# A change to a kernel

A Trainium2 kernel in raw Bass. Each change is traced through the code before it is run; then its result is given, and at the end why.

## The inputs

From the reference program:

~~~python
kernel_name = 'mk_macaron_d1_jaxref_r8_90a7e0'
_drawn_inputs = setup_inputs
def setup_inputs(seed: int=0):
    np.random.seed(seed)
    _w = jnp.asarray
    def _L0_attn_setup():
        import jax, jax.numpy as jnp
        import numpy as np
        N_HEAD = 16
        EPS = 1e-05
        ROPE_BASE = 10000.0
        key = jax.random.key(seed)
        ks = jax.random.split(key, 6)
        B, T, C = (2, 256, 128)
        s = 0.02
        return {'x': jax.random.normal(ks[0], (B, T, C), dtype=jnp.float32), 'wq': jax.random.normal(ks[1], (C, C), dtype=jnp.float32) * s, 'wk': jax.random.normal(ks[2], (C, C), dtype=jnp.float32) * s, 'wv': jax.random.normal(ks[3], (C, C), dtype=jnp.float32) * s, 'wproj': jax.random.normal(ks[4], (C, C), dtype=jnp.float32) * s, 'g_rms': jnp.ones((C // N_HEAD,), dtype=jnp.float32)}
    _L0_attn_in = _L0_attn_setup()
    def _L0_ffn_setup():
        import jax, jax.numpy as jnp
        import numpy as np
        D_MODEL, D_FF, N_EXP = (128, 512, 8)
        key = jax.random.key(seed)
        ks = jax.random.split(key, 8)
        s = lambda fan_in: 1.0 / np.sqrt(fan_in)
        x = jax.random.normal(ks[0], (4, 256, D_MODEL), dtype=jnp.float32)
        Wr = jax.random.uniform(ks[1], (N_EXP, D_MODEL), jnp.float32, -s(D_MODEL), s(D_MODEL))
        br = jax.random.uniform(ks[2], (N_EXP,), jnp.float32, -s(D_MODEL), s(D_MODEL))
        W1 = jax.random.uniform(ks[3], (N_EXP, D_FF, D_MODEL), jnp.float32, -s(D_MODEL), s(D_MODEL))
        b1 = jax.random.uniform(ks[4], (N_EXP, D_FF), jnp.float32, -s(D_MODEL), s(D_MODEL))
        W2 = jax.random.uniform(ks[5], (N_EXP, D_MODEL, D_FF), jnp.float32, -s(D_FF), s(D_FF))
        b2 = jax.random.uniform(ks[6], (N_EXP, D_MODEL), jnp.float32, -s(D_FF), s(D_FF))
        return {'x': x, 'Wr': Wr, 'br': br, 'W1': W1, 'b1': b1, 'W2': W2, 'b2': b2}
    _L0_ffn_in = _L0_ffn_setup()
    _d = {'L0_attn_x': _L0_attn_in['x'], 'L0_attn_wq': _L0_attn_in['wq'], 'L0_attn_wk': _L0_attn_in['wk'], 'L0_attn_wv': _L0_attn_in['wv'], 'L0_attn_wproj': _L0_attn_in['wproj'], 'L0_attn_g_rms': _L0_attn_in['g_rms'], 'L0_ffn_Wr': _L0_ffn_in['Wr'], 'L0_ffn_br': _L0_ffn_in['br'], 'L0_ffn_W1': _L0_ffn_in['W1'], 'L0_ffn_b1': _L0_ffn_in['b1'], 'L0_ffn_W2': _L0_ffn_in['W2'], 'L0_ffn_b2': _L0_ffn_in['b2']}
    _x0 = _d['L0_attn_x']
    _d['L0_attn_x'] = jax.random.normal(jax.random.fold_in(jax.random.key(seed), 1), (16, 256, 128), dtype=_x0.dtype)
    del _x0
    return _d
def setup_inputs(seed=0):
    import zlib
    import numpy as np
    out = dict(_drawn_inputs(seed))
    spreads = {'L0_attn_g_rms': (1.0, 0.6)}
    factors = {'L0_attn_wq': 6.196, 'L0_attn_wk': 8.0, 'L0_attn_wv': 5.443, 'L0_attn_wproj': 5.307}
    for name, (base, spread) in spreads.items():
        noise = np.random.default_rng([zlib.crc32(name.encode()), seed]).standard_normal(out[name].shape)
        drawn = base * np.exp(spread * noise) if base else spread * noise
        out[name] = jnp.asarray(drawn.astype(out[name].dtype))
    for name, factor in factors.items():
        out[name] = (out[name] * factor).astype(out[name].dtype)
    return out
~~~

## The kernel

This version passes the check below. Parts that the changes do not touch are left out, as marked.

~~~python
import concourse.bass as bass
from concourse import mybir
from contextlib import ExitStack
import numpy as np
P = 128
SEQ_TILES = 2
N_SEQ = 16
N_TILES = N_SEQ * SEQ_TILES
T = SEQ_TILES * P
N_HEAD = 16
HD = P // N_HEAD
N_EXP = 8
# ... lines 13 to 16 left out
N_PAIR = N_TILES // 2
# ... lines 18 to 23 left out
R_WS = 3
# ... lines 25 to 29 left out
R_V = 5
# ... lines 31 to 33 left out
GROUPS = (8, 16, N_TILES)
SINGLE, SECOND = GROUPS[0] + N_EXP - 1, GROUPS[1] + N_EXP - 1
# ... lines 36 to 49 left out
COPY_TILE = {SINGLE + 2: 0, SECOND + 3: 1}
# ... lines 51 to 58 left out
CAP = N_TILES * P + P
R_X2 = 15
ROUTE_LOTS = ((0, 12), (12, 20), (20, 26), (26, 32))
LAST_LOT = len(ROUTE_LOTS) - 1
# ... lines 63 to 92 stand in the diff
GATHER_STEP = [0, 1, 2, 3, 4, 5, 6, 9, 10, 13, 14, 17, 18, 21, 22, 25]
def program(nc, x, wqkvT, wpT, g_rms, wrT, br, w1T, b1, w2T, b2,
            ident, before, ones, expert_rank, tile_start, rope_cos, rope_sin, out):
    F32, F32R, I32, BF16 = mybir.dt.float32, mybir.dt.float32r, mybir.dt.int32, mybir.dt.bfloat16
    ALU, ACT, AX = mybir.AluOpType, mybir.ActivationFunctionType, mybir.AxisListType.X
    ds = bass.ds
    rows = nc.dram_tensor("rows", [N_TILES * P, ROW_STEP], F32).ap()
    slots = nc.dram_tensor("slots", [N_EXP * CAP + P, ROW], F32).ap()
    mid = nc.dram_tensor("mid", [S_TILES * P, P], F32).ap()
    mid_first = nc.dram_tensor("mid_first", [SINGLE * P, P], F32).ap()
    mid_second = nc.dram_tensor("mid_second", [SECOND * P, P], F32).ap()
# ... lines 104 to 106 left out
    with ctx:
        def sb(name, shape, dt=F32):
            return ctx.enter_context(nc.sbuf_tensor(name, shape, dt))
        def pb(name, shape=(P, 512), dt=F32):
            return ctx.enter_context(nc.psum_tensor(name, list(shape), dt))
        def sem(name):
            return ctx.enter_context(nc.semaphore(name))
# ... lines 114 to 129 left out
        I = sb("I", [P, P])
        Before = sb("Before", [P, P])
        Ahead = sb("Ahead", [P, P], BF16)
        Ones = sb("Ones", [P, P], BF16)
# ... lines 134 to 136 left out
        Start = sb("Start", [P, S_TILES])
        Region = sb("Region", [P, N_EXP])
# ... lines 139 to 158 left out
        Base = sb("Base", [P, N_EXP])
        Pad = sb("Pad", [P, N_EXP])
        PadI = sb("PadI", [P, N_EXP], I32)
        End = sb("End", [P, N_EXP])
# ... lines 163 to 170 left out
        ExpC = sb("ExpC", [P, S_TILES, N_EXP])
        ExpF = sb("ExpF", [P, S_TILES])
        ExpI = sb("ExpI", [P, S_TILES], I32)
        Exp2I = sb("Exp2I", [P, S_TILES], I32)
        OffF = sb("OffF", [P, S_TILES])
        OffI = sb("OffI", [P, S_TILES], I32)
        Counts = sb("Counts", [P, N_EXP])
        SentI = sb("SentI", [P, N_EXP], I32)
        Gap = sb("Gap", [P, N_EXP])
        Done = sb("Done", [P, N_EXP + 1])
        Taken = sb("Taken", [P, N_EXP])
        Run = sb("Run", [P, len(ROUTE_LOTS), N_EXP], BF16)
# ... lines 183 to 203 left out
        Ws = sb("Ws", [P, R_WS, D_FF])
# ... lines 205 to 213 left out
        Rr = sb("Rr", [P, 2, SEQ_TILES * 2 * N_HEAD])
        Rot = sb("Rot", [P, 2, 2, SEQ_TILES, P])
# ... lines 216 to 222 stand in the diff
        NmaxT = sb("NmaxT", [P, 2, T], F32R)
        YuT = sb("YuT", [P, N_GRP, T])
# ... lines 225 to 230 left out
        PS = pb("PS", [P, 8, 512])
# ... lines 232 to 261 left out
        sent_ready = sem("sent_ready")
        lot_out = [sem(f"lot_out{i}") for i in range(len(ROUTE_LOTS))]
# ... lines 264 to 267 left out
        offs_ready = sem("offs_ready")
# ... lines 269 to 274 left out
        slots_ready = sem("slots_ready")
# ... lines 276 to 303 left out
        emptied6 = sem("emptied6")
        filled7 = sem("filled7")
# ... lines 306 to 312 left out
        rot_ready = sem("rot_ready")
        rn_ready = sem("rn_ready")
# ... lines 315 to 320 stand in the diff
        exp_ready = sem("exp_ready")
        rden_ready = sem("rden_ready")
# ... lines 323 to 329 left out
        LOT_ROWS = [slice(a, b) for a, b in ROUTE_LOTS]
# ... lines 331 to 334 left out
        def lot_total(i):
            a, b = ROUTE_LOTS[i]
            return by_tile(SeenE, LOT_ROWS[i])[:, b - a - 1, :]
# ... lines 338 to 366 left out
        def use(bank, *key):
            used[bank] += 1
            where[key] = bank, used[bank]
        def late(n):
            return 0 <= n and group(n + QKT_LEAD)
        for n in range(FIRST, END):
            swap = late(n) and n % 2 == 0
            if group(n - 1) and n % 2 == 0:
                use(6, "yu", n // 2 - 1)
            for what, lead in (("yb", -5), ("nmaxT", 2), ("proj", -8)):
                if seq(n, lead) >= 0:
                    use(6 if swap else 7, what, seq(n, lead))
            if seq(n, -7) >= 0 or seq(n, 17) >= 0:
                use(7, "turn", n)
            if group(n + QKT_LEAD) and n < 0:
                use(7, "qkT", n + QKT_LEAD)
# ... lines 383 to 391 stand in the diff
            return FILLED[where[key][0]], where[key][1]
        def emptied(*key):
            return EMPTIED[where[key][0]], where[key][1]
        def free(*key):
            return EMPTIED[where[key][0]], where[key][1] - 1
        def qkT_bank(m):
            return 7 if m < QKT_LEAD else max_bank(m - 1, 0)
        def qkT_turned(m):
            return filled("qkT", m) if m < QKT_LEAD else (qkT_ps, m - QKT_LEAD + 1)
        def qkT_copied(m):
            return emptied("qkT", m) if m < QKT_LEAD else (qkT_ready, m - QKT_LEAD + 1)
# ... lines 403 to 410 stand in the diff
            return 6 + n % 2 if n < SINGLE else 1 if n < S_TILES else (1, 6)[n % 2]
        def tile_expert(k, t):
            return (Exp2I if k and t >= FIRST_FULL else ExpI)[0:1, t:t + 1]
# ... lines 414 to 426 left out
        def _(sp):
# ... lines 428 to 447 left out
            def maxima_rows(b):
                sp.wait_ge(*emptied("nmaxT", b))
# ... lines 450 to 452 left out
            def late_loads():
# ... lines 454 to 461 left out
                sp.dma_start(slots[N_EXP * CAP:N_EXP * CAP + P, :], Sent[:]).then_inc(sent_out, 16)
            for s in range(S_TILES):
# ... lines 464 to 466 left out
                if s in COPY_TILE:
                    tiles, whole, more = ((SINGLE, mid_first, mid_second), (SECOND, mid_second, mid))[COPY_TILE[s]]
                    for u in range(R_YS):
                        sp.wait_ge(y_kept[u], 16 * count(0, tiles - 1, u))
                    if COPY_TILE[s]:
                        sp.wait_ge(copied, 16)
                    sp.dma_start(more[0:tiles * P, :], whole).then_inc(copied, 16)
# ... lines 474 to 489 left out
            def lot_stored(i):
                sp.wait_ge(lot_out[i], 16 * (ROUTE_LOTS[i][1] - ROUTE_LOTS[i][0]))
            sp.wait_ge(offs_ready, 1)
# ... lines 493 to 496 left out
            sp.wait_ge(offs_ready, 2)
# ... lines 498 to 500 left out
            sp.wait_ge(sent_ready, 1)
# ... lines 502 to 504 left out
            sp.wait_ge(offs_ready, 3)
# ... lines 506 to 516 left out
        def _(pool):
# ... lines 518 to 525 left out
            nc.gpsimd.iota(Region[:], [[CAP, N_EXP]], channel_multiplier=0, allow_small_or_imprecise_dtypes=True).then_inc(const_done, 1)
# ... lines 527 to 534 left out
            nc.gpsimd.memset(Ones[:], 1.0).then_inc(const_done, 1)
            nc.gpsimd.memset(Ranks32[:, 0, :], float(N_TILES)).then_inc(const_done, 1)
# ... lines 537 to 544 left out
            nc.gpsimd.tensor_copy(Ahead[:], Before[:]).then_inc(after_ready, 1)
            pool.wait_ge(after_ready, 1)
            nc.gpsimd.tensor_tensor(After, NotBefore, I[:], ALU.subtract).then_inc(after_ready, 1)
            pauses = [0]
            def pause(columns=PAUSE):
                if pauses[0]:
                    pool.wait_ge(paused, pauses[0])
                nc.gpsimd.memset(Unread[:, 0:columns], 0.0).then_inc(paused, 1)
                pauses[0] += 1
            def gather(t):
# ... lines 555 to 561 left out
                pause()
            def stored(tiles):
                for u in range(R_YS):
                    pool.wait_ge(y_kept[u], 16 * count(0, tiles - 1, u))
            def place(i, j):
                if j == ROUTE_LOTS[i][0]:
                    pool.wait_ge(lot_ready, i + 1)
                pool.indirect_dma_start(
# ... lines 570 to 576 stand in the diff
                pool.indirect_dma_start(
# ... lines 578 to 585 stand in the diff
                    X[:, j, :], None, whole,
                    bass.IndirectOffsetOnAxis(ap=SlotI[:, j:j + 1], axis=0),
                    bounds_check=tiles * P - 1, oob_is_err=False).then_inc(mid_in[lot(j)], 16)
                pause()
            pool_norms = list(range(POOL_LOTS, N_LOT + 1)) + [N_LOT + 1 + i for i in (*POOL_NORM_AT.values(), LAST_LOT)]
            pool_logits = [*POOL_LOGITS_AT.values(), LAST_LOT]
            def lot_layernorm(i):
# ... lines 593 to 599 left out
                pt(Dm[:, r], St[:, r, 1], St[:, r, 4], ALU.subtract)
# ... lines 601 to 610 left out
            def rope(b, tt):
                u = b % 2
                pool.wait_ge(*emptied(f"qkv{tt}", b))
# ... lines 614 to 654 left out
            def lot_logits(i):
# ... lines 656 to 659 left out
                pool.wait_ge(*emptied("proj", r.stop // SEQ_TILES - 1))
# ... lines 661 to 671 left out
                lot_link(nc.gpsimd.tensor_tensor(Half[:, r, 0:2], Half[:, r, 0:2], Half[:, r, 2:4], op))
                lot_link(nc.gpsimd.tensor_tensor(into[:, r], Half[:, r, 0], Half[:, r, 1], op))
# ... lines 674 to 680 stand in the diff
                nc.gpsimd.tensor_copy(SlotI[:, r], SlotF[:, r]).then_inc(lot_ready, 1)
            def step(n):
# ... lines 683 to 741 left out
        def _(pe):
# ... lines 743 to 760 left out
            def totals():
# ... lines 762 to 764 left out
                nc.tensor.matmul(PS[:, 3, 0:2 * N_EXP], Ones[:], Seen[:, GROUPS[0] - 1:GROUPS[1]:GROUPS[1] - GROUPS[0], :], start=True, stop=True)
                nc.tensor.matmul(PS[:, 3, 2 * N_EXP:3 * N_EXP], Ones[:], every, start=True, stop=True)
                nc.tensor.matmul(PS[:, 3, 3 * N_EXP:4 * N_EXP], Ahead[:], first, start=True, stop=True)
                for at, ahead, own in ((4, first, second), (5, second, every)):
                    nc.tensor.matmul(PS[:, 3, at * N_EXP:(at + 1) * N_EXP], After, ahead, start=True, stop=False)
# ... lines 770 to 783 stand in the diff
                for j in range(N_TILES):
                    if j % COL_TILES == 0:
# ... lines 786 to 790 left out
            def experts(k):
# ... lines 792 to 827 left out
                def begin():
                    pe.wait_ge(slots_ready, k + 1)
# ... lines 830 to 833 left out
                def run():
                    for t in range(1 if k else 0, S_TILES + 1):
                        if k and t - 1 in TABLES:
                            pe.wait_ge(slots_ready, TABLES[t - 1])
# ... lines 838 to 864 left out
            def project_qkv(b, tt):
                if tt == 0:
                    pe.wait_ge(*emptied("turn", N_GRP * b - 17))
                pe.wait_ge(*free(f"qkv{tt}", b))
                nc.tensor.matmul(PS[:, bank_of(f"qkv{tt}", b), 0:3 * P + N_EXP], XnT[:, b % 2, tt * P:(tt + 1) * P], Wqkv[:],
                                 start=True, stop=True).then_inc(filled(f"qkv{tt}", b)[0], 1)
            def qk_transpose(m):
# ... lines 872 to 878 left out
                else:
                    pe.wait_ge(*free("qkT", m))
# ... lines 881 to 904 left out
            def max_transpose(b):
# ... lines 906 to 908 left out
                last.then_inc(filled("nmaxT", b)[0], 1)
# ... lines 910 to 932 left out
            def values(m):
# ... lines 934 to 936 left out
                if m % 2 == 0:
                    pe.wait_ge(*free("yu", m // 2))
                weights = Vg[:, b % R_V].rearrange("p t k c -> p t (k c)")
# ... lines 940 to 946 left out
            def y_transpose(b):
                pe.wait_ge(*emptied("yu", 2 * b + 1))
# ... lines 949 to 952 left out
                last.then_inc(filled("yb", b)[0], 1)
            def turn(n):
# ... lines 955 to 957 left out
                if b >= 0:
                    pe.wait_ge(*emptied("yb", b))
# ... lines 960 to 966 left out
            def project(b):
                pe.wait_ge(*emptied("turn", N_GRP * b + 7))
# ... lines 969 to 971 left out
                last.then_inc(filled("proj", b)[0], 1)
# ... lines 973 to 981 left out
            def small(n):
                for key in (("yb", seq(n, -5)), ("nmaxT", seq(n, 2)), ("proj", seq(n, -8)), ("turn", n)):
                    if key in where:
                        pe.wait_ge(*free(*key))
                        break
                if n in FILL_MAXIMA:
                    fill_const(FILL_MAXIMA[n], bank_of("nmaxT", seq(n, 2)))
# ... lines 989 to 994 left out
                if ("turn", n) in where:
                    turn(n)
# ... lines 997 to 1004 stand in the diff
                    max_scores(n + MAX_LEAD, 0)
                if n == TAIL - 1:
# ... lines 1007 to 1009 left out
                    small(n)
                if n == TAIL - 1:
# ... lines 1012 to 1017 stand in the diff
                    pe.wait_ge(*emptied("qkv1", 3))
                    fill_const(FILL_START, 6)
# ... lines 1020 to 1027 left out
                if late(n):
# ... lines 1029 to 1049 left out
            for i, bank in enumerate(B2_BANKS):
                nc.tensor.matmul(PS[:, bank, :], Unit[0:1, :], B2row[:, i * D_FF:(i + 1) * D_FF], start=True, stop=True).then_inc(b2_ps, 1)
# ... lines 1052 to 1066 left out
        def _(act):
# ... lines 1068 to 1087 left out
            def experts(k):
                K0 = k * S_TILES
                def x_evacuate(t):
                    n = K0 + t
                    act.wait_ge(xsT_ps, n + 1)
                    if n >= 2:
                        act.wait_ge(h_ps, n - 1)
                    copy(XsT[:, n % 2, :], PS[:, xt_bank(n), 0:P]).then_inc(xsT_ready, 1)
# ... lines 1096 to 1105 left out
                def w_copy(t):
                    n = K0 + t
                    e = act.value_load(tile_expert(k, t), min_val=0, max_val=N_EXP - 1)
                    if n >= R_WS:
                        act.wait_ge(h_ps, n - R_WS + 1)
                    copy(Ws[:, n % R_WS, :], W1[:, ds(e * D_FF, D_FF)]).then_inc(ws_ready, 1)
                    if k:
                        if t >= R_BS:
                            act.wait_ge(hA_ready, n - R_BS + 1)
                            act.wait_ge(hB_ready, relus(n - R_BS + 1))
                        copy(Bs[:, bias(n), :], B1T[:, ds(e * FC, FC)]).then_inc(bs_ready, 1)
# ... lines 1117 to 1126 stand in the diff
                            x_evacuate(t + 1)
                        relu(t)
                        if k and t == LAST["inverse"]:
                            inverse_deviation(N_LOT + len(ROUTE_LOTS))
                        if not first and t + 1 < S_TILES:
                            x_evacuate(t + 1)
                        if t + R_WS < S_TILES:
                            if k and t == 0:
                                act.wait_ge(ws_ready, K0 + R_WS)
                                act.wait_ge(bs_ready, K0 + R_WS)
                            if k and t + R_WS in TABLES:
                                act.wait_ge(slots_ready, TABLES[t + R_WS])
                            w_copy(t + R_WS)
# ... lines 1140 to 1162 left out
            def yu_copy(j):
                b = j // 2
                act.wait_ge(*filled("yu", j))
                if b >= 2:
                    act.wait_ge(*filled("yb", b - 2))
                copy(YuT[:, j % N_GRP, :], PS[:, 6, 0:T]).then_inc(emptied6, 1)
            def max_copy(b):
                act.wait_ge(*filled("nmaxT", b))
                if b >= 2:
                    act.wait_ge(score_ps, 2 * N_GRP * (b - 1))
                nc.scalar.activation(NmaxT[:, b % 2, :], PS[:, bank_of("nmaxT", b), 0:T], ACT.Copy, bias=-1.0, scale=-1.0).then_inc(emptied("nmaxT", b)[0], 1)
            def turn_copy(n):
                b, c = seq(n, -7), seq(n, 17)
                act.wait_ge(*filled("turn", n))
                if b >= 0:
                    last = copy(YnT[:], PS[:, 7, 0:T])
                if c >= 0:
                    if c >= 2:
                        act.wait_ge(*filled("qkv1", c - 2))
                    last = copy(XnT[:, c % 2, 0:T], PS[:, 7, T:2 * T])
                last.then_inc(emptied7, 1)
            def qkv_square(b, tt):
                act.wait_ge(*filled(f"qkv{tt}", b))
# ... lines 1186 to 1189 left out
            def qkv_copy(b, tt):
                if b >= 2:
                    act.wait_ge(rot_ready, 2 * (b - 2) + 2)
                if b >= R_V:
                    act.wait_ge(*filled("yu", 2 * (b - R_V) + 1))
                copy(QkRaw[:, b % 2, tt, :], PS[:, bank_of(f"qkv{tt}", b), 0:2 * P + N_EXP])
                copy(Vg[:, b % R_V, tt, :, 0:GH * 32].rearrange("p k (h r) -> p k h r", r=32)[:, :, :, 0:HD],
                     PS[:, bank_of(f"qkv{tt}", b), 2 * P + N_EXP:3 * P + N_EXP].rearrange("p (k h d) -> p k h d", k=N_GRP, d=HD)).then_inc(emptied(f"qkv{tt}", b)[0], 1)
# ... lines 1198 to 1220 left out
            def small_copy(n):
                if seq(n, 2) >= 0:
                    max_copy(seq(n, 2))
                if ("turn", n) in where:
                    turn_copy(n)
# ... lines 1226 to 1232 left out
            def step(n):
                if group(n):
# ... lines 1235 to 1246 stand in the diff
                    qkT_copy(n + QKT_LEAD)
                if late(n):
                    first_copy(n)
                    second_square(n)
                    small_copy(n)
# ... lines 1252 to 1255 left out
                if not late(n):
# ... lines 1257 to 1286 left out
        def _(dve):
            def link(ins):
                links[0] += 1
                ins.then_inc(step_done, 1)
                dve.wait_ge(step_done, links[0])
            links = [0]
            tt_, ts_ = nc.vector.tensor_tensor, nc.vector.tensor_scalar
# ... lines 1294 to 1306 left out
            def variance(i):
# ... lines 1308 to 1312 left out
                ts_(Var[:, r], Var[:, r], 1.0 / P, EPS, ALU.mult, ALU.add).then_inc(ln_var, 1)
# ... lines 1314 to 1329 left out
            def settled():
                dve.wait_ge(step_done, links[0])
            def mark(ins):
                links[0] += 1
                ins.then_inc(step_done, 1)
# ... lines 1335 to 1381 left out
            def lot_ties(i):
                r = LOT_ROWS[i]
                settled()
                mark(tt_(Lg[:, r], by_tile(HotE, r), ranks(r), ALU.mult))
            def lot_pick(i):
                r = LOT_ROWS[i]
                settled()
                mark(nc.vector.tensor_reduce(Mx[:, r], Lg[:, r], AX, ALU.max))
                settled()
                mark(tt_(by_tile(HotE, r), ranks(r), over_experts(Mx, r), ALU.is_equal))
            def lot_seen(i):
                settled()
                mark(seen(LOT_ROWS[i]))
                settled()
                if i == 0:
                    run = nc.vector.tensor_copy(Run[:, 0, :], lot_total(i))
                else:
# ... lines 1399 to 1411 stand in the diff
                link(ts_(Gap[:], Pad[:], -1.0, float(CAP), ALU.mult, ALU.add))
                tile_experts(0, FIRST_FULL, ExpI).then_inc(slots_ready, 1)
                dve.wait_ge(slots_ready, 2)
                tile_offsets(0, FIRST_FULL)
                nc.vector.tensor_copy(OffI[:, 0:FIRST_FULL], OffF[:, 0:FIRST_FULL]).then_inc(offs_ready, 1)
                nc.vector.memset(Done[:, N_EXP:N_EXP + 1], 0.0)
                link(ts_(End[:], End[:], float(FIRST_FULL * P), None, ALU.min))
                nc.vector.tensor_copy(Done[:, 0:1], End[:, 0:1])
                link(tt_(Done[:, 1:N_EXP], End[:, 1:N_EXP], End[:, 0:N_EXP - 1], ALU.subtract))
            def more_tiles():
                whole_tiles(Counts[:], False)
                tt_(Gap[:], Done[:, 1:N_EXP + 1], Done[:, 0:N_EXP], ALU.subtract)
# ... lines 1424 to 1460 stand in the diff
                    half = slice(r * N_TILES // 2, (r + 1) * N_TILES // 2)
                    dve.wait_ge(logits_ps, r + 1)
# ... lines 1463 to 1497 left out
                wide = [P, N_PAIR, S_TILES, 2]
                tt_(AtTile[:], Tile[:].unsqueeze(1).to_broadcast(wide), pairs(DivF[:]).to_broadcast(wide), ALU.is_equal).then_inc(at_tile, 1)
                dve.wait_ge(at_tile, 1)
                tt_(Ids[:, :, 0, :, :], AtTile[:], pairs(FromEnd[:]).to_broadcast(wide), ALU.mult).then_inc(ids_ready, 1)
# ... lines 1502 to 1508 left out
                wide = [P, S_TILES, len(GROUPS) * N_EXP]
# ... lines 1510 to 1514 left out
                ts_(ExpI[:], ExpI[:], N_EXP - 1, None, ALU.bitwise_and).then_inc(slots_ready, 1)
                dve.wait_ge(slots_ready, 1)
                dve.wait_ge(b1_ready, 1)
                dve.wait_ge(b2_ready, 1)
            def experts(k):
# ... lines 1520 to 1529 left out
                def number(t):
                    if k and t in TABLES:
                        dve.wait_ge(slots_ready, TABLES[t])
# ... lines 1533 to 1561 left out
                def weights():
                    for t in range(R_WS):
                        n, e = K0 + t, number(t)
                        nc.vector.tensor_copy(Ws[:, n % R_WS, :], W1[:, ds(e * D_FF, D_FF)]).then_inc(ws_ready, 1)
                        nc.vector.tensor_copy(Bs[:, bias(n), :], B1T[:, ds(e * FC, FC)]).then_inc(bs_ready, 1)
# ... lines 1567 to 1570 left out
                def run():
                    for t in range(S_TILES + 1):
                        if not k and tail(t):
                            maxima(t - TAIL_TILE, 0)
                        elif t < S_TILES:
                            relu(t)
# ... lines 1577 to 1595 stand in the diff
                        if k:
                            if t > 1:
# ... lines 1598 to 1617 left out
            def rope_tables():
# ... lines 1619 to 1623 left out
                for qk in range(2):
                    scale = HD ** -0.5 if qk == 0 else 1.0
                    for a, c in ((0, half), (half, 0)):
                        wide = [P, SEQ_TILES, half]
# ... lines 1628 to 1635 left out
            def xn(b):
                dve.wait_ge(ln_rstd, lot(SEQ_TILES * b) + 1)
                if b >= 2:
                    dve.wait_ge(*filled("turn", N_GRP * (b - 2) - 17))
# ... lines 1640 to 1644 left out
            def rope(b, tt):
                u = b % 2
                dve.wait_ge(*emptied(f"qkv{tt}", b))
# ... lines 1648 to 1667 left out
            def sums(b):
                u = b % 2
                dve.wait_ge(*emptied("qkv1", b))
                if b >= 2:
                    dve.wait_ge(rr_ready, b - 1)
                nc.vector.tensor_reduce(Ss[:, u], Sq[:, u].rearrange("p q t (h d) -> p (q t h) d", d=HD),
                                        AX, ALU.add).then_inc(ss_ready, 1)
# ... lines 1675 to 1690 left out
            def maxima(m, pair):
                b, g = divmod(m, N_GRP)
                dve.wait_ge(smax_ps, 2 * m + pair + 1)
                if b >= 2:
                    dve.wait_ge(*filled("nmaxT", b - 2))
                at = 64 * pair + g
                nc.vector.tensor_reduce(Smax[:, b % 2, :, at:at + 33:32].rearrange("p t h -> p h t"),
                                        PS[:, max_bank(m, pair):max_bank(m, pair) + 2, :].rearrange("p h (t s) -> p h t s", s=T),
                                        AX, ALU.max).then_inc(smax_ready, 1)
            def y_normalise(b):
                dve.wait_ge(*filled("yb", b))
# ... lines 1702 to 1704 left out
                if b >= 1:
                    dve.wait_ge(*filled("turn", N_GRP * (b - 1) + 7))
# ... lines 1707 to 1709 left out
            def residual(b):
                dve.wait_ge(*filled("proj", b))
                xs = X[:, SEQ_TILES * b:SEQ_TILES * (b + 1), :]
                ps = PS[:, bank_of("proj", b), 0:SEQ_TILES * (P + N_EXP)].rearrange("p (t d) -> p t d", d=P + N_EXP)
# ... lines 1714 to 1716 left out
                tt_(lg, ps[:, :, P:P + N_EXP], lg, ALU.add).then_inc(emptied("proj", b)[0], 1)
            def residual_stats(b):
                dve.wait_ge(*emptied("proj", b))
                stats(slice(SEQ_TILES * b, SEQ_TILES * b + SEQ_TILES), stats_done)
            def small_take(n):
                if seq(n, -5) >= 0:
                    y_normalise(seq(n, -5))
                if seq(n, -8) >= 0:
                    residual(seq(n, -8))
# ... lines 1726 to 1733 stand in the diff
                    small_take(n)
                if late(n) and seq(n - 1, -8) >= 0:
# ... lines 1736 to 1743 left out
                if late(n):
# ... lines 1745 to 1749 left out
                if n in STATS_AT:
                    reload(STATS_AT[n])
                    if STATS_AT[n] < POOL_LOTS:
# ... lines 1753 to 1758 stand in the diff
                    lot_ties(TIES_AT[n])
                if n in PICK_AT:
                    lot_pick(PICK_AT[n])
                if n in SEEN_AT:
                    lot_seen(SEEN_AT[n])
                if norm_seq(n) >= 0:
# ... lines 1765 to 1772 stand in the diff
                    more_tiles()
            def last_lot(t, place):
                i = LAST_LOT
# ... lines 1776 to 1782 stand in the diff
                    mark(nc.vector.tensor_reduce(Mx[:, r], Lg[:, r], AX, ALU.max))
                if (t, place) == (6, 1):
                    settled()
                    mark(tt_(hot, Lg[:, r], over_experts(Mx, r), ALU.is_ge))
                if (t, place) == (6, 2):
                    settled()
                    mark(tt_(Lg[:, r], hot, ranks(r), ALU.mult))
                if (t, place) == (7, 0):
                    settled()
                    mark(nc.vector.tensor_reduce(Mx[:, r], Lg[:, r], AX, ALU.max))
                if (t, place) == (7, 1):
                    settled()
                    mark(tt_(hot, ranks(r), over_experts(Mx, r), ALU.is_equal))
                if (t, place) == (7, 2):
                    settled()
                    mark(seen(r))
                if (t, place) == (7, 3):
# ... lines 1800 to 1811 stand in the diff
                    mark(tt_(Gap[:], Done[:, 1:N_EXP + 1], Done[:, 0:N_EXP], ALU.subtract))
                if (t, place) == (10, 0):
                    settled()
                    mark(ts_(PadI[:], PadI[:], shift, shift, ALU.logical_shift_right, ALU.logical_shift_left))
                if (t, place) == (10, 1):
                    settled()
                    mark(nc.vector.tensor_copy(Pad[:], PadI[:]))
                if (t, place) == (10, 2):
                    settled()
                    mark(tt_(Pad[:], Pad[:], Done[:, 0:N_EXP], ALU.subtract))
                if (t, place) == (11, 0):
                    settled()
                    mark(nc.vector.tensor_tensor_scan(End[:], OneCol[:, 0:N_EXP], Pad[:], 0.0, ALU.mult, ALU.add))
                    mark(tt_(Gap[:], Gap[:], Pad[:], ALU.subtract))
                if (t, place) == (11, 2):
# ... lines 1827 to 1833 left out
                if (t, place) == (12, 1):
                    settled()
                    ts_(Exp2I[:, tiles], ExpF[:, tiles], float(N_EXP - 1), None, ALU.min).then_inc(slots_ready, 1)
# ... lines 1837 to 1843 left out
                if (t, place) == (13, 2):
                    settled()
                    ts_(OffI[:, tiles], OffF[:, tiles], Done[:, 0:1], float(N_EXP * CAP), ALU.add, ALU.min).then_inc(offs_ready, 1)
# ... lines 1847 to 1861 left out
            weights, begin, run = experts(0)
            begin()
            run()
            weights, begin, run = experts(1)
# ... lines 1866 to 1906 left out
~~~

## The check

Each version is built for the chip and then run in the instruction-level simulator with its race detector on. The run must end, and the outputs must be finite and agree with the reference within bounds. A version can fail by a data race, a semaphore race, a deadlock, NaN or inf, wrong values, a read of memory that it has not written, or a refusal by the build. The simulator fills memory that was never written with NaN and refuses most reads of bytes that still belong to an earlier tile.

## Change 1, to the kernel above

~~~diff
--- before.py
+++ after.py
@@ -63,30 +63,30 @@
 POOL_NORM_AT = {32: 0, 44: 1, 57: 2}
 INVERSE_AT = {34: 0, 46: 1, 58: 2}
 POOL_LOGITS_AT = {35: 0, 46: 1, 58: 2}
-LARGEST_AT = {38: 0, 50: 1, 59: 2}
-TIES_AT = {39: 0, 51: 1, 59: 2}
-PICK_AT = {42: 0, 51: 1, 59: 2}
-SEEN_AT = {46: 0, 54: 1, 59: 2}
-RANK_AT = {47: 0, 55: 1, 61: 2}
-POOL_SLOT_AT = {47: 0, 55: 1, 61: 2}
-DRAIN_AT, WEIGHTS_AT = 29, 61
-STORE_AT = {48: (0,), 49: (1,), 50: (2,), 51: (3, 4), 52: (5, 6), 53: (7, 8), 54: (9, 10), 55: (11,),
-            56: (12, 13), 57: (14, 15), 58: (16, 17), 59: (18, 19),
+LARGEST_AT = {38: 0, 48: 1, 59: 2}
+TIES_AT = {39: 0, 49: 1, 59: 2}
+PICK_AT = {42: 0, 50: 1, 59: 2}
+SEEN_AT = {43: 0, 51: 1, 59: 2}
+RANK_AT = {44: 0, 52: 1, 61: 2}
+POOL_SLOT_AT = {45: 0, 54: 1, 62: 2}
+DRAIN_AT, WEIGHTS_AT = 29, 59
+STORE_AT = {45: (0,), 47: (1, 2), 48: (3, 4), 50: (5, 6), 51: (7, 8), 52: (9, 10), 53: (11,),
+            54: (12, 13), 55: (14, 15), 56: (16, 17), 57: (18, 19),
             62: (20, 21), 63: (22, 23, 24), 64: (25,)}
-TABLE_AT, SCALE_AT, MORE_AT = 58, 62, 63
+RANK_BANK, RANK_COLUMN = 6, 496
+TABLE_AT, SCALE_AT, MORE_AT = 58, 61, 62
 FIRST_FULL = ROUTE_LOTS[1][1] - N_EXP + 1
 FULL = ROUTE_LOTS[LAST_LOT - 1][1] - N_EXP + 1
 TAIL = 65
 FIRST_ROWS = 3
 PAUSE = 352
-LONG_PAUSE = 480
 STORES_BEHIND = 3
 DRAIN_TILE = 27
 LATE_LOADS = 3
 TABLES = {FIRST_FULL: 3, FULL: 4}
 DRAIN = {1: (65,), 2: (66, 67), 3: (68,)}
 FILL_MAXIMA = {58: 6}
-FILL_FIRST, FILL_START = (22, 5), 3
+FILL_FIRST, FILL_START = (22, 2), 3
 LAST = {"norm": 0, "inverse": 5, "rank": 9}
 DVE_ROPES = 2
 XN_AT = {-20: 0, -16: 1, -10: 2, -8: 3, -2: 4}
@@ -216,7 +216,7 @@
         RotB = sb("RotB", [P, 2, SEQ_TILES, P])
         Rn = sb("Rn", [P, 2, SEQ_TILES * 2 * N_HEAD, HD])
         Zero = sb("Zero", [P, HD])
-        Unread = sb("Unread", [P, LONG_PAUSE])
+        Unread = sb("Unread", [P, PAUSE])
         HL = sb("HL", [P, 2, 2, SEQ_TILES, N_HEAD, 4, HD], F32R)
         QkT = sb("QkT", [P, R_QK, 2, T], F32R)
         Smax = sb("Smax", [P, 2, SEQ_TILES, P])
@@ -315,6 +315,8 @@
         hi_ready = sem("hi_ready")
         hl_ready = sem("hl_ready")
         max_in = [sem(f"max_in{u}") for u in range(R_QK)]
+        rank_ps = sem("rank_ps")
+        rank_taken = sem("rank_taken")
         smax_ps = sem("smax_ps")
         smax_ready = sem("smax_ready")
         score_ps = sem("score_ps")
@@ -383,9 +385,6 @@
             for what, lead in (("qkv0", 16), ("qkv1", 14)):
                 if seq(n, lead) >= 0:
                     use(7 if swap else 6, what, seq(n, lead))
-            if n in RANK_AT:
-                use(6, "rank", RANK_AT[n])
-        use(7, "rank", len(ROUTE_LOTS) - 1)
         def bank_of(*key):
             return where[key][0]
         def filled(*key):
@@ -403,8 +402,7 @@
         def norm_seq(n, ahead=0):
             b = [b for b in range(N_SEQ) if n == N_GRP * b - (11 if b < 3 else 10) - ahead]
             return b[0] if b else -1
-        def rank_bank(i):
-            return bank_of("rank", i)
+        Counted = PS[:, RANK_BANK, RANK_COLUMN:RANK_COLUMN + 2 * N_EXP]
         def xt_bank(n):
             return n % 2 if n < SINGLE else 0
         def y_bank(n):
@@ -570,7 +568,8 @@
                     slots, bass.IndirectOffsetOnAxis(ap=SlotI[:, j:j + 1], axis=0),
                     XX[:, j, 0:ROW], None,
                     bounds_check=N_EXP * CAP - 1, oob_is_err=False).then_inc(lot_out[i], 16)
-                pause()
+                if i < LAST_LOT:
+                    pause()
             def scatter(t):
                 n = S_TILES + t
                 pool.wait_ge(y_ready, n + 1)
@@ -578,8 +577,6 @@
                     out, bass.IndirectOffsetOnAxis(ap=Xs2[:, t % R_X2, P + 2:P + 3].bitcast(I32), axis=0),
                     Xs2[:, t % R_X2, 0:P], None,
                     bounds_check=N_TILES * P - 1, oob_is_err=False).then_inc(ring_moved[t % R_X2], 16)
-                if t <= STORES_BEHIND:
-                    pause(LONG_PAUSE)
             def fetch(j):
                 whole, tiles = (mid_first, SINGLE) if j < GROUPS[0] else (mid_second, SECOND) if j < GROUPS[1] else (mid, S_TILES)
                 pool.indirect_dma_start(
@@ -674,7 +671,7 @@
             def lot_slots(i):
                 r = LOT_ROWS[i]
                 shape = [P, r.stop - r.start, N_EXP]
-                pool.wait_ge(*emptied("rank", i))
+                pool.wait_ge(rank_taken, i + 1)
                 lot_link(nc.gpsimd.tensor_tensor(Place[:, r], by_tile(SeenE, r), Base[:].unsqueeze(1).to_broadcast(shape), ALU.add))
                 lot_link(nc.gpsimd.tensor_tensor(Place[:, r], Place[:, r], by_tile(HotE, r), ALU.mult))
                 over_experts(SlotF, Place, r, ALU.add)
@@ -770,14 +767,12 @@
                     last = nc.tensor.matmul(PS[:, 3, at * N_EXP:(at + 1) * N_EXP], Ahead[:], own, start=False, stop=True)
                 last.then_inc(counts_ps, 1)
             def rank(i):
-                bank = rank_bank(i)
-                pe.wait_ge(*free("rank", i))
                 pe.wait_ge(totals_ready, i + 2)
                 if i:
-                    nc.tensor.matmul(PS[:, bank, 0:N_EXP], Ones[:], Run[:, i - 1, :], start=True, stop=False)
-                last = nc.tensor.matmul(PS[:, bank, 0:N_EXP], Ahead[:], lot_total(i), start=(i == 0), stop=True)
-                last = nc.tensor.matmul(PS[:, bank, N_EXP:2 * N_EXP], Ones[:], Run[:, i, :], start=True, stop=True)
-                last.then_inc(filled("rank", i)[0], 1)
+                    pe.wait_ge(rank_taken, i)
+                    nc.tensor.matmul(Counted[:, 0:N_EXP], Ones[:], Run[:, i - 1, :], start=True, stop=False)
+                nc.tensor.matmul(Counted[:, 0:N_EXP], Ahead[:], lot_total(i), start=(i == 0), stop=True)
+                nc.tensor.matmul(Counted[:, N_EXP:2 * N_EXP], Ones[:], Run[:, i, :], start=True, stop=True).then_inc(rank_ps, 1)
             def invert():
                 pe.wait_ge(ids_ready, 2)
                 nc.tensor.matmul(PS[:, 3, 0:2 * S_TILES], Ones[:], Ranks32[:].rearrange("p a t -> p (a t)"), start=True, stop=False)
@@ -997,8 +992,6 @@
             def step(n):
                 if group(n):
                     scores(n)
-                if n in RANK_AT:
-                    rank(RANK_AT[n])
                 if n == 0:
                     pe.wait_ge(y_ready, S_TILES)
                 if group(n + MAX_LEAD) and n >= 0:
@@ -1012,6 +1005,8 @@
                     first()
                 if group(n - 1):
                     values(n - 1)
+                if n in RANK_AT:
+                    rank(RANK_AT[n])
                 if group(n + QKT_LEAD) and n < 0:
                     qk_transpose(n + QKT_LEAD)
                 if n == 0:
@@ -1117,10 +1112,13 @@
                 def begin():
                     act.wait_ge(slots_ready, 1)
                     act.wait_ge(w1_in, 16 * 2)
-                    for t in range(R_WS):
+                    w_copy(0)
+                    x_evacuate(0)
+                    for t in range(1, R_WS):
                         w_copy(t)
                 def run():
-                    x_evacuate(0)
+                    if k:
+                        x_evacuate(0)
                     for t in range(S_TILES):
                         first = not tail(K0 + t) and not (k and t in DRAIN)
                         if first and t + 1 < S_TILES:
@@ -1235,12 +1233,14 @@
                     exps(n, 0)
                 if late(n - 1):
                     second_copy(n - 1)
-                if not late(n):
+                if not late(n) and n not in FILL_MAXIMA:
                     small_copy(n)
                 if n in ROOT_BETWEEN:
                     inverse_deviation(ROOT_BETWEEN[n])
                 if group(n):
                     exps(n, 1)
+                if n in FILL_MAXIMA:
+                    small_copy(n)
                 if group(n - 1) and n % 2 == 0:
                     yu_copy(n // 2 - 1)
                 if group(n + QKT_LEAD):
@@ -1399,13 +1399,12 @@
                     run = tt_(Run[:, i, :], Run[:, i - 1, :], lot_total(i), ALU.add)
                 run.then_inc(totals_ready, 1)
             def lot_take(i):
-                rank = PS[:, rank_bank(i), 0:2 * N_EXP]
-                dve.wait_ge(*filled("rank", i))
+                dve.wait_ge(rank_ps, i + 1)
                 if i:
                     dve.wait_ge(lot_ready, i)
-                    link(nc.vector.tensor_copy(Counts[:], rank[:, N_EXP:2 * N_EXP]))
-                nc.vector.scalar_tensor_tensor(out=Base[:], in0=rank[:, 0:N_EXP], scalar=-1.0, in1=Region[:],
-                                               op0=ALU.add, op1=ALU.add).then_inc(emptied("rank", i)[0], 1)
+                    link(nc.vector.tensor_copy(Counts[:], Counted[:, N_EXP:2 * N_EXP]))
+                nc.vector.scalar_tensor_tensor(out=Base[:], in0=Counted[:, 0:N_EXP], scalar=-1.0, in1=Region[:],
+                                               op0=ALU.add, op1=ALU.add).then_inc(rank_taken, 1)
             def full_table():
                 whole_tiles(Counts[:], False)
                 ends()
@@ -1424,37 +1423,22 @@
                 link(tt_(Pad[:], Pad[:], Done[:, 0:N_EXP], ALU.subtract))
                 ends()
                 link(tt_(Gap[:], Gap[:], Pad[:], ALU.subtract))
-            def more_table(t, place):
                 tiles = slice(FIRST_FULL, FULL)
                 wide = [P, FULL - FIRST_FULL, N_EXP]
-                if (t, place) == (1, 0):
-                    settled()
-                    mark(tt_(ExpC[:, tiles], End[:].unsqueeze(1).to_broadcast(wide),
-                             Start[:, 0:FULL - FIRST_FULL].unsqueeze(2).to_broadcast(wide), ALU.is_le))
-                    mark(ts_(Gap[:], Gap[:], float(CAP), None, ALU.add))
-                if (t, place) == (2, 1):
-                    settled()
-                    mark(nc.vector.tensor_reduce(ExpF[:, tiles], ExpC[:, tiles], AX, ALU.add))
-                if (t, place) == (3, 0):
-                    settled()
-                    ts_(Exp2I[:, tiles], ExpF[:, tiles], float(N_EXP - 1), None, ALU.min).then_inc(slots_ready, 1)
-                    mark(tt_(ExpC[:, tiles], ExpC[:, tiles], Gap[:].unsqueeze(1).to_broadcast(wide), ALU.mult))
-                if (t, place) == (4, 0):
-                    settled()
-                    mark(nc.vector.tensor_reduce(OffF[:, tiles], ExpC[:, tiles], AX, ALU.add))
-                    mark(ts_(End[:], End[:], float((FULL - FIRST_FULL) * P), None, ALU.min))
-                if (t, place) == (4, 2):
-                    settled()
-                    mark(tt_(OffF[:, tiles], OffF[:, tiles], Start[:, 0:FULL - FIRST_FULL], ALU.add))
-                if (t, place) == (5, 0):
-                    settled()
-                    ts_(OffI[:, tiles], OffF[:, tiles], Done[:, 0:1], float(N_EXP * CAP), ALU.add, ALU.min).then_inc(offs_ready, 1)
-                    nc.vector.tensor_copy(Taken[:, 0:1], End[:, 0:1])
-                    mark(tt_(Taken[:, 1:N_EXP], End[:, 1:N_EXP], End[:, 0:N_EXP - 1], ALU.subtract))
-                if (t, place) == (5, 2):
-                    dve.wait_ge(offs_ready, 2)
-                    settled()
-                    mark(tt_(Done[:, 0:N_EXP], Done[:, 0:N_EXP], Taken[:], ALU.add))
+                tt_(ExpC[:, tiles], End[:].unsqueeze(1).to_broadcast(wide),
+                    Start[:, 0:FULL - FIRST_FULL].unsqueeze(2).to_broadcast(wide), ALU.is_le)
+                link(ts_(Gap[:], Gap[:], float(CAP), None, ALU.add))
+                nc.vector.tensor_reduce(ExpF[:, tiles], ExpC[:, tiles], AX, ALU.add)
+                link(ts_(End[:], End[:], float((FULL - FIRST_FULL) * P), None, ALU.min))
+                ts_(Exp2I[:, tiles], ExpF[:, tiles], float(N_EXP - 1), None, ALU.min).then_inc(slots_ready, 1)
+                tt_(ExpC[:, tiles], ExpC[:, tiles], Gap[:].unsqueeze(1).to_broadcast(wide), ALU.mult)
+                nc.vector.tensor_copy(Taken[:, 0:1], End[:, 0:1])
+                link(tt_(Taken[:, 1:N_EXP], End[:, 1:N_EXP], End[:, 0:N_EXP - 1], ALU.subtract))
+                link(nc.vector.tensor_reduce(OffF[:, tiles], ExpC[:, tiles], AX, ALU.add))
+                link(tt_(OffF[:, tiles], OffF[:, tiles], Start[:, 0:FULL - FIRST_FULL], ALU.add))
+                ts_(OffI[:, tiles], OffF[:, tiles], Done[:, 0:1], float(N_EXP * CAP), ALU.add, ALU.min).then_inc(offs_ready, 1)
+                dve.wait_ge(offs_ready, 2)
+                link(tt_(Done[:, 0:N_EXP], Done[:, 0:N_EXP], Taken[:], ALU.add))
             def route():
                 every = slice(0, N_TILES)
                 for r in range(2):
@@ -1577,19 +1561,16 @@
                         if t + 1 < S_TILES:
                             e = number(t + 1)
                         if k:
-                            more_table(t, 0)
                             last_lot(t, 0)
                         if t + 2 < S_TILES:
                             scale(t + 2)
                         if k:
-                            more_table(t, 1)
                             last_lot(t, 1)
                         if t + 1 < S_TILES:
                             load(t + 1, e)
                         if k:
                             if t == 1:
                                 step(*DRAIN[t])
-                            more_table(t, 2)
                             last_lot(t, 2)
                         if t >= 1:
                             output(t - 1)
@@ -1726,8 +1707,6 @@
                     if not late(n + 1):
                         residual_stats(seq(n, -8))
             def step(n):
-                if n in RANK_AT:
-                    lot_take(RANK_AT[n])
                 if group(n + MAX_LEAD) and n >= 0:
                     maxima(n + MAX_LEAD, 0)
                 if not late(n):
@@ -1753,6 +1732,10 @@
                         layernorm(STATS_AT[n])
                 if seq(n, 13) >= 0:
                     sums(seq(n, 13))
+                if n in RANK_AT:
+                    lot_take(RANK_AT[n])
+                if n == WEIGHTS_AT:
+                    weights()
                 if n in LARGEST_AT:
                     lot_largest(LARGEST_AT[n])
                 if n in TIES_AT:
@@ -1765,8 +1748,6 @@
                     normalise(norm_seq(n))
                 if n == TABLE_AT:
                     full_table()
-                if n == WEIGHTS_AT:
-                    weights()
                 if n == SCALE_AT:
                     begin()
                 if n == MORE_AT:
@@ -1776,7 +1757,6 @@
                 r = slice(*ROUTE_LOTS[i])
                 hot = by_tile(HotE, r)
                 tiles, wide = slice(FULL, S_TILES), [P, S_TILES - FULL, N_EXP]
-                rank = PS[:, rank_bank(i), 0:2 * N_EXP]
                 shift = P.bit_length() - 1
                 if (t, place) == (6, 0):
                     dve.wait_ge(lg_ready, i + 1)
@@ -1800,12 +1780,12 @@
                     settled()
                     tt_(Run[:, i, :], Run[:, i - 1, :], lot_total(i), ALU.add).then_inc(totals_ready, 1)
                 if (t, place) == (9, 0):
-                    dve.wait_ge(*filled("rank", i))
+                    dve.wait_ge(rank_ps, i + 1)
                     dve.wait_ge(lot_ready, i)
-                    tt_(SentI[:], rank[:, N_EXP:2 * N_EXP], Region[:], ALU.add).then_inc(sent_ready, 1)
-                    mark(nc.vector.tensor_copy(Counts[:], rank[:, N_EXP:2 * N_EXP]))
-                    nc.vector.scalar_tensor_tensor(out=Base[:], in0=rank[:, 0:N_EXP], scalar=-1.0, in1=Region[:],
-                                                   op0=ALU.add, op1=ALU.add).then_inc(emptied("rank", i)[0], 1)
+                    tt_(SentI[:], Counted[:, N_EXP:2 * N_EXP], Region[:], ALU.add).then_inc(sent_ready, 1)
+                    mark(nc.vector.tensor_copy(Counts[:], Counted[:, N_EXP:2 * N_EXP]))
+                    nc.vector.scalar_tensor_tensor(out=Base[:], in0=Counted[:, 0:N_EXP], scalar=-1.0, in1=Region[:],
+                                                   op0=ALU.add, op1=ALU.add).then_inc(rank_taken, 1)
                 if (t, place) == (9, 2):
                     settled()
                     mark(ts_(PadI[:], Counts[:], float(P - 1), None, ALU.add))
~~~

### Trace

1. Hunks in order.
- Constants: the route steps move (`RANK_AT` 44, 52, 61; `POOL_SLOT_AT` 45, 54, 62; `STORE_AT`, `WEIGHTS_AT` 59, `SCALE_AT` 61, `MORE_AT` 62); new `RANK_BANK, RANK_COLUMN = 6, 496`; `LONG_PAUSE` removed; `FILL_FIRST` (22, 2).
- `Unread` shrinks to [128, 352].
- New semaphores `rank_ps`, `rank_taken`.
- `use(6, "rank", ...)` and `use(7, "rank", ...)` leave the bank 6 and bank 7 chains.
- `rank_bank` is replaced by `Counted = PS[:, 6, 496:512]`.
- Pool `place`: no pause for lot 3; `scatter`: long pause removed.
- Pool `lot_slots` waits on `rank_taken`.
- PE `rank`: writes `Counted`, drops `free("rank", i)`, waits `rank_taken >= i`, increments `rank_ps`.
- PE `step`: `rank` moves behind `values(n - 1)`.
- ACT `begin`/`run`: `x_evacuate(0)` of pass 0 moves behind `w_copy(0)`.
- ACT `step`: `small_copy(58)` moves behind `exps(58, 1)`.
- DVE `lot_take`: reads `Counted`, new semaphores.
- DVE `more_table` is folded into `more_tiles` (ExpC, Gap, End, ExpF, Exp2I, Taken, OffF, OffI, Done; `slots_ready`, `offs_ready`).
- DVE `step`: `lot_take` and `weights` move.
- DVE `last_lot` (9, 0): reads `Counted`.

2. Shapes and counts. 496 + 16 = 512 fp32 columns, bytes 1984 to 2047 of bank 6, inside the bank. Every remaining `pause()` uses 352 columns, the width of `Unread`. `rank_ps` reaches 1, 2, 3, 4 for lots 0 to 3; DVE waits for i + 1; `rank_taken` reaches 1, 2, 3 in `lot_take` and 4 in `last_lot`. PE `rank(i)` waits `rank_taken >= i`, so `Counted` is not rewritten under a DVE read. For i >= 1, `Base` is rewritten only after `dve.wait_ge(lot_ready, i)`. Each new semaphore has one incrementing engine. The chains `filled`/`emptied` are renumbered by `use`, on both sides at once.

3. Written bits. `rank(1)`: `Ones x Run[0]` with `start=True`, then `Ahead x lot_total(1)` with `start=False` on columns 496:504, then `start=True` on 504:512. The three are consecutive on PE, so the third clears bits after the first group is complete. Does `rank(0)` at n = 44 cut an open group of bank 6? `values(m)` waits `free("yu", m // 2)` only `if m % 2 == 0`, and `yu_copy(n // 2 - 1)` runs at even n. So `values(42)` at n = 43 opens yu 21 and `values(43)` at n = 44 closes it. `rank(0)` follows the close. At n = 52 likewise for yu 25. At n = 61, `values(60)` opens yu 30, then `rank(2)` issues `start=True` into bank 6, then `values(61)` follows at n = 62. The Trainium skill, PSUM — Partial Sum Buffer, states that a first matmul clears the bits of the whole bank on the quadrants it writes. Whether `values(61)` accumulates onto `values(60)` is in lines 940 to 946, left out; this stays open.

4. Bank 6 against ACT at n = 44. The same skill page states that two engines on one bank and quadrant collide even at disjoint columns, reads against reads included, so ordering must be per bank. PE order at n = 44: `values(43)`, which raises `filled("yu", 21)`, then `rank(0)`: `pe.wait_ge(totals_ready, 2)` and two matmuls into `PS[:, 6, 496:512]` on 128 partitions. ACT at n = 44: `act.wait_ge(*filled("yu", 21))`, then `copy(YuT[:, j % N_GRP, :], PS[:, 6, 0:T])`. What orders the rank matmuls against that copy?
- Copy before matmuls: this needs a PE wait that covers ACT's copy, such as one on `emptied6` for yu 21. The removed line `pe.wait_ge(*free("rank", i))` did this job for the bank's previous user. The waits left in `rank(0)` are `totals_ready >= 2` only, raised by DVE `lot_seen(0)` at n = 43, one step before `values(43)` closes yu 21.
- Matmuls before copy: ACT waits only for `values(43)` and `filled("yb", b - 2)`, both issued earlier on PE than `rank(0)`. ACT never waits on `rank_ps`.
A PE write and an ACT read of bank 6 are both released by the end of `values(43)` with no semaphore between them.

5. Bank 6 against DVE at n = 44. `lot_take(0)`: `dve.wait_ge(rank_ps, 1)`, then `scalar_tensor_tensor(out=Base, in0=Counted[:, 0:8], ...)`, a DVE read of bank 6. The next bank 6 user: with `swap` true at a late even n, `use(6 if swap else 7, ...)` puts nmaxT or proj there; otherwise `values(44)` at n = 45 opens yu 22 after `pe.wait_ge(*free("yu", 22))`. That wait counts `emptied6`. `lot_take` formerly raised `emptied("rank", i)`, which is `emptied6`; it now raises `rank_taken`, which PE first waits on in `rank(1)` at n = 52. So `values(44)` waits for ACT's copy and not directly for DVE's read. An indirect path would need a PE wait by n = 45 that covers `lot_take(0)`, such as one on a later DVE increment; `maxima(n + MAX_LEAD, 0)` of step 44 stands ahead of it, and the later ones are left out. A second conflict, possible or certain by the omitted lines; step 4 needs none of them.

6. n = 52 repeats step 4: `values(51)`, `rank(1)`, ACT `yu_copy(25)`. `rank_taken >= 1` was met eight steps earlier and carries nothing about yu 25. At n = 61 `free("yu", 30)` precedes `rank(2)`, so ACT is clear, but `lot_take(2)` on DVE reads bank 6 while `values(61)` writes it without a wait on `rank_taken`. Lot 3 moves from bank 7 to bank 6 at `LAST["rank"]` = 9 of pass 1; `y_bank(n)` for n >= S_TILES is `(1, 6)[n % 2]`, so expert outputs share that bank with no chain entry.

7. `more_tiles`. `tt_(ExpC ...)` has no increment; `link(ts_(Gap ...))` follows and waits before `tensor_reduce(ExpF, ExpC)`. The PSUM page gives the VectorE queue as strict FIFO, so the link on the later instruction stands between writer and reader. `ExpF` is read after `link(ts_(End ...))`. `End` is read by the first `tt_` and rewritten after the Gap link. `tt_(ExpC, ExpC, Gap)` follows the End link; `Taken` is complete at its link; `Done` is updated after `dve.wait_ge(offs_ready, 2)`. `offs_ready`: 1 at `full_table` (58), 2 at `more_tiles` (62), 3 in `last_lot`; `slots_ready` 2, 3, 4, matching `TABLES`. `Counts` of lot 2 is written at n = 61, before 62. `Exp2I[:, 13:19]` (FIRST_FULL = 20 - 8 + 1, FULL = 26 - 8 + 1) has no earlier reader in those columns.

8. Moved calls. `weights()` at 59 reads `ExpI` written by `full_table` at 58, behind `dve.wait_ge(slots_ready, 2)`; its writes to `Ws` rest on waits around lines 1533 to 1561, left out. `full_table` needs `Counts` of lot 1, written at 52. Deadlock question at n = 44: PE waits `totals_ready >= 2` from DVE step 43; DVE waits `rank_ps >= 1` at step 44; Pool waits `rank_taken >= 1` at 45; `lot_take(1)` at 52 waits `lot_ready >= 1` from Pool step 45. The arrows run forward. `x_evacuate(0)` in `begin` waits `xsT_ps >= 1`; `ws_ready` still counts 1, 2, 3 in order. `small_copy(58)` only delays `emptied`; whether `exps(58, 1)` depends on it lies in omitted lines.

9. Weighing. The unordered pair of step 4 exists on every schedule and is met first, at n = 44: the rank matmuls into bank 6 against ACT's `yu_copy(21)`, then the DVE read of step 5. The bytes differ, so the report depends on the detector tracking banks. The cleared bits at n = 61 come later and are only possible. The forecast is a PSUM bank conflict on bank 6, reported as a data race.

Verdict before the run: it fails with a data race (chance of passing: 14 in 100).

### Result

The version failed with a data race.

~~~text
PsumBankConflict: PSUM bank conflict (core 0): Activation READ(PS) and the earlier PE WRITE(PS) both use PSUM bank 6, partitions 0-31, and nothing orders them: the earlier instruction is PE instruction #2013 and engine Activation is only synchronized with PE instructions through #2011.
Prior Instruction I-6630 :  PE Matmult out=[dt.float32@PS_set+3576:[[4096, 128], [1, 8]]] in=[dt.bfloat16@Run_set:[[32, 128], [1, 8]], dt.bfloat16@Ones_set:[[128, 128], [1, 128]]] start_tensor_calc=True stop_tensor_calc=True tile_size=(128, 128) tile_position=(0, 0)  update:S[rank_ps]++1
Current Instruction I-11202 : ACT Activation wait:S[filled7]>=50 out=[dt.float32@YuT_set+256:[[1024, 128], [1, 256]]] in=[dt.float32@PS_set+3072:[[4096, 128], [1, 256]], 0, 1, 0] func=ActivationFunctionType.Copy  update:S[emptied6]++1
~~~

## Why change 1 failed

Another version passed the same check. Against the failing version (the hunks that bear on the fault; 6 others are left out):

~~~diff
--- before.py
+++ after.py
@@ -67,13 +67,12 @@
 TIES_AT = {39: 0, 49: 1, 59: 2}
 PICK_AT = {42: 0, 50: 1, 59: 2}
 SEEN_AT = {43: 0, 51: 1, 59: 2}
-RANK_AT = {44: 0, 52: 1, 61: 2}
+RANK_AT = {45: 0, 52: 1, 62: 2}
 POOL_SLOT_AT = {45: 0, 54: 1, 62: 2}
 DRAIN_AT, WEIGHTS_AT = 29, 59
 STORE_AT = {45: (0,), 47: (1, 2), 48: (3, 4), 50: (5, 6), 51: (7, 8), 52: (9, 10), 53: (11,),
             54: (12, 13), 55: (14, 15), 56: (16, 17), 57: (18, 19),
             62: (20, 21), 63: (22, 23, 24), 64: (25,)}
-RANK_BANK, RANK_COLUMN = 6, 496
 TABLE_AT, SCALE_AT, MORE_AT = 58, 61, 62
 FIRST_FULL = ROUTE_LOTS[1][1] - N_EXP + 1
 FULL = ROUTE_LOTS[LAST_LOT - 1][1] - N_EXP + 1
@@ -385,6 +382,9 @@
             for what, lead in (("qkv0", 16), ("qkv1", 14)):
                 if seq(n, lead) >= 0:
                     use(7 if swap else 6, what, seq(n, lead))
+            if n in RANK_AT:
+                use(6 if n % 2 else 7, "rank", RANK_AT[n])
+        use(7, "rank", len(ROUTE_LOTS) - 1)
         def bank_of(*key):
             return where[key][0]
         def filled(*key):
@@ -402,7 +402,8 @@
         def norm_seq(n, ahead=0):
             b = [b for b in range(N_SEQ) if n == N_GRP * b - (11 if b < 3 else 10) - ahead]
             return b[0] if b else -1
-        Counted = PS[:, RANK_BANK, RANK_COLUMN:RANK_COLUMN + 2 * N_EXP]
+        def rank_bank(i):
+            return bank_of("rank", i)
         def xt_bank(n):
             return n % 2 if n < SINGLE else 0
         def y_bank(n):
@@ -767,12 +768,14 @@
                     last = nc.tensor.matmul(PS[:, 3, at * N_EXP:(at + 1) * N_EXP], Ahead[:], own, start=False, stop=True)
                 last.then_inc(counts_ps, 1)
             def rank(i):
+                bank = rank_bank(i)
+                pe.wait_ge(*free("rank", i))
                 pe.wait_ge(totals_ready, i + 2)
                 if i:
-                    pe.wait_ge(rank_taken, i)
-                    nc.tensor.matmul(Counted[:, 0:N_EXP], Ones[:], Run[:, i - 1, :], start=True, stop=False)
-                nc.tensor.matmul(Counted[:, 0:N_EXP], Ahead[:], lot_total(i), start=(i == 0), stop=True)
-                nc.tensor.matmul(Counted[:, N_EXP:2 * N_EXP], Ones[:], Run[:, i, :], start=True, stop=True).then_inc(rank_ps, 1)
+                    nc.tensor.matmul(PS[:, bank, 0:N_EXP], Ones[:], Run[:, i - 1, :], start=True, stop=False)
+                last = nc.tensor.matmul(PS[:, bank, 0:N_EXP], Ahead[:], lot_total(i), start=(i == 0), stop=True)
+                last = nc.tensor.matmul(PS[:, bank, N_EXP:2 * N_EXP], Ones[:], Run[:, i, :], start=True, stop=True)
+                last.then_inc(filled("rank", i)[0], 1)
             def invert():
                 pe.wait_ge(ids_ready, 2)
                 nc.tensor.matmul(PS[:, 3, 0:2 * S_TILES], Ones[:], Ranks32[:].rearrange("p a t -> p (a t)"), start=True, stop=False)
@@ -992,6 +995,8 @@
             def step(n):
                 if group(n):
                     scores(n)
+                if n in RANK_AT and n % 2:
+                    rank(RANK_AT[n])
                 if n == 0:
                     pe.wait_ge(y_ready, S_TILES)
                 if group(n + MAX_LEAD) and n >= 0:
@@ -1005,7 +1010,7 @@
                     first()
                 if group(n - 1):
                     values(n - 1)
-                if n in RANK_AT:
+                if n in RANK_AT and n % 2 == 0:
                     rank(RANK_AT[n])
                 if group(n + QKT_LEAD) and n < 0:
                     qk_transpose(n + QKT_LEAD)
@@ -1399,12 +1404,13 @@
                     run = tt_(Run[:, i, :], Run[:, i - 1, :], lot_total(i), ALU.add)
                 run.then_inc(totals_ready, 1)
             def lot_take(i):
-                dve.wait_ge(rank_ps, i + 1)
+                rank = PS[:, rank_bank(i), 0:2 * N_EXP]
+                dve.wait_ge(*filled("rank", i))
                 if i:
                     dve.wait_ge(lot_ready, i)
-                    link(nc.vector.tensor_copy(Counts[:], Counted[:, N_EXP:2 * N_EXP]))
-                nc.vector.scalar_tensor_tensor(out=Base[:], in0=Counted[:, 0:N_EXP], scalar=-1.0, in1=Region[:],
-                                               op0=ALU.add, op1=ALU.add).then_inc(rank_taken, 1)
+                    link(nc.vector.tensor_copy(Counts[:], rank[:, N_EXP:2 * N_EXP]))
+                nc.vector.scalar_tensor_tensor(out=Base[:], in0=rank[:, 0:N_EXP], scalar=-1.0, in1=Region[:],
+                                               op0=ALU.add, op1=ALU.add).then_inc(emptied("rank", i)[0], 1)
             def full_table():
                 whole_tiles(Counts[:], False)
                 ends()
~~~

The message names the last matmul of `rank(0)`: `PS_set+3576` is 6 × 512 + 504, `Run` is at offset 0, and it updates `rank_ps`. The reader is `yu_copy`: `PS_set+3072` is bank 6 and `YuT_set+256` is slot 1, likely j = 21 at n = 44.

The change put `Counted` in bank 6, dropped `pe.wait_ge(*free("rank", i))` and placed `rank` behind `values(n - 1)`. ACT waits for `filled("yu", 21)`, likely PE #2011. The two rank matmuls follow, ending at #2013, and no wait orders them against that copy.

The columns are disjoint (496:512 against 0:256). The Trainium skill, PSUM — Partial Sum Buffer, states that two engines collide on one bank and quadrant whatever the columns; the message agrees. On a chip an overlap raises the collision error and can corrupt the read (not run).

`yu_copy` is unchanged; the `use` chain protected it. The repair restores that chain, a cure: `use(6 if n % 2 else 7, "rank", ...)`, the `free("rank", i)` wait, and `emptied("rank", i)` in `lot_take`. Lot 0 moves to n = 45, after yu 21 is emptied and ahead of `values(44)`. Steps 52 and 62 and the last lot use bank 7.

The trace's further suspected faults, which the run did not reach, are absent there: the DVE read is chained, and `rank(2)` no longer falls inside yu 30.

The trace in hindsight. Step 4 decided it: `rank(0)` behind `values(43)` against `yu_copy(21)` on bank 6, with no wait in either direction. The message settles the doubt of step 9, since the detector reports by bank although the columns differ. Step 3 (whether `values(61)` accumulates across `rank(2)`) and step 5 (an indirect path ordering the DVE read) rested on left-out lines and stay open, because the run stopped at the earlier conflict. Step 8 also rested on left-out lines for the `Ws` writes and `exps(58, 1)`.

To carry over. When a small PSUM result moves into spare columns of a bank that another engine reads or writes, check that its matmuls and its reads are ordered against every other user of that bank. Semaphores private to the new region need not order the bank's other users.
